# A change to a kernel

A Trainium2 kernel in raw Bass. Each change is traced through the code before it is run; then its result is given, and at the end why.

## The inputs

From the reference program:

~~~python
kernel_name = 'mk_vit_tower_d2_tok_img1024_r4_7f2948'
~~~

The reference program's inputs, by name, type and shape:

~~~text
x: float32 [8, 3, 256, 256]
L0_tok_scharr: float32 [2, 1, 3, 3]
L0_attn_w_qkv: float32 [256, 768]
L0_attn_b_qkv: float32 [768]
L0_attn_w_proj: float32 [256, 256]
L0_attn_b_proj: float32 [256]
L0_ffn_weight: float32 [256, 256]
L1_attn_W_qkv: float32 [768, 256]
L1_attn_b_qkv: float32 [768]
L1_attn_W_proj: float32 [256, 256]
L1_attn_b_proj: float32 [256]
L1_attn_proj_mat: float32 [64, 16]
L1_ffn_clip_x: float32 [1]
L1_ffn_clip_down: float32 [1]
L1_ffn_w_gate: float32 [704, 256]
L1_ffn_w_up: float32 [704, 256]
L1_ffn_w_down: float32 [256, 704]
~~~

## The kernel

This version passes the check below. Parts that the changes do not touch are left out, as marked.

~~~python
from contextlib import ExitStack
import concourse.bass as bass
from concourse import mybir
F32 = mybir.dt.float32
BF16 = mybir.dt.bfloat16
ALU = mybir.AluOpType
ACT = mybir.ActivationFunctionType
AX = mybir.AxisListType
RMAX = bass.bass_isa.ReduceOp.max
RADD = bass.bass_isa.ReduceOp.add
P = 128
IMG, CH, S, D = 8, 3, 256, 256
T = S // P
# ... lines 14 to 19 left out
MC = (HID + P - 1) // P
# ... lines 21 to 25 left out
GROUPS = 8
# ... lines 27 to 29 left out
GRAY = (0.2989, 0.587, 0.114)
# ... lines 31 to 42 left out
def later(b):
    return not (isinstance(b, int) and b == 0)
def present(i):
    return {k: not isinstance(i, int) or 0 <= i + k < IMG for k in range(-5, 6)}
def run_steps(engine, step, behind, ahead):
    for i in range(-ahead, behind + 1):
        step(i)
    with engine.Fori(behind + 1, IMG - ahead) as i:
        step(i)
    for i in range(IMG - ahead, IMG + behind):
        step(i)
def first(b):
    return isinstance(b, int) and b == 0
# ... lines 56 to 68 left out
def build(nc, x, scharr, w0, b0, wp0, bp0, wt, w1, b1, wp1, bp1, pm, clip_x, clip_d, wg, wu, wd, out):
    with ExitStack() as ctx:
# ... lines 71 to 81 left out
        scale = [sb(f"ffn_scale{i}", [P, MC]) for i in range(2)]
# ... lines 83 to 85 left out
        per_image_layers(nc, x, scharr, w0, b0, wp0, bp0, wt, w1, b1, wp1, bp1, pm, clip_x, clip_d, wg, wu, wd,
                         hall, xall, ident, identb, ones, small, stat, wT, wdT, scale, dcols, sig, xmaxs)
        gated_feed_forward(nc, hall, xall, ident, identb, small, stat, wT, wdT, scale, dcols, sig, xmaxs, out)
def per_image_layers(nc, x, scharr, w0, b0, wp0, bp0, wt, w1, b1, wp1, bp1, pm, clip_x, clip_d, wg, wu, wd,
                     hall, xall, ident, identb, ones, small, stat, wT, wdT, scale, dcols, sig, xmaxs):
    with ExitStack() as ctx:
# ... lines 92 to 95 left out
        def sem(name):
            return ctx.enter_context(nc.semaphore(name))
# ... lines 98 to 113 left out
        xin = sb("xin", [P, CH * T, D])
        gpad = sb("gpad", [P, T, D + 2])
# ... lines 116 to 119 left out
        h = [sb(f"h{i}", [P, T, D]) for i in range(3)]
        hb = [sb(f"hb{i}", [P, T, D]) for i in range(2)]
        bst = [sb(f"bst{i}", [P, T, 6]) for i in range(4)]
        mv = [sb(f"mv{i}", [P, T, 2]) for i in range(4)]
        vare = [sb(f"vare{i}", [P, T]) for i in range(4)]
        rstd = [sb(f"rstd{i}", [P, T]) for i in range(4)]
        fence = sb("fence", [P, 8])
        xn = [sb("xn_tokens", [P, T, D]), *[sb("xn", [P, T, D])] * 2]
        xt = sb("xt", [P, KC, S])
        qkf = [sb(f"qkf{i}", [P, 4, S]) for i in range(2)]
        parts = [sb(f"parts{i}", [P, PARTS, 4, S], BF16) for i in range(2)]
        qs0 = sb("qs0", [AUG, NH, S], BF16)
        ks0 = sb("ks0", [AUG, NH, S], BF16)
        qks1 = sb("qks1", [AUG, NH // 2, 2, 2, S], BF16)
        va = [sb(f"va{i}", [P, T, NH, VW]) for i in range(2)]
        negm = [sb(f"negm{i}", [P, T, NH]) for i in range(2)]
        negk = sb("negk", [P, T, NH])
        mres = [sb(f"mres{i}", [P, T, NH]) for i in range(2)]
        mpart = [sb(f"mpart{i}", [P, T, P // NH, NH], BF16) for i in range(2)]
        mt = [sb(f"mt{i}", [PARTS * NH, S], BF16) for i in range(2)]
        pt = sb("pt", [P, 4, 2, T, S])
        kp = sb("kp", [P, T, NH * NF])
        qp = sb("qp", [P, NH // 2, S])
        kvt = sb("kvt", [P, D])
        kvd = sb("kvd", [P, NH // 2, 2, VW])
        outt = sb("outt", [P, SLOTS * S])
# ... lines 146 to 152 stand in the diff
        qpb = qp[:].rearrange("p q s -> p (q s)").bitcast(BF16)
        wn = [ptf[:, i * MC * D:(i + 1) * MC * D].rearrange("p (m d) -> p m d", d=D) for i in range(2)]
        wdn = kpf[:, 0:KC * HID].rearrange("p (c n) -> p c n", c=KC)
        wq = [qpb[:, i * MC * D:(i + 1) * MC * D].rearrange("p (m d) -> p m d", d=D) for i in range(2)]
        wdq = outt[:].bitcast(BF16)[:, 0:KC * HID].rearrange("p (c n) -> p c n", c=KC)
        diag = kpf[:, KC * HID:KC * HID + KC * P].rearrange("p (c n) -> p c n", c=KC)
        winv = sb("ffn_winv", [P, 2 * MC + KC])
        dscale = sb("ffn_dscale", [P, KC])
        clip = sb("ffn_clip", [P, 2])
        w_rows = [P] * (MC - 1) + [HLAST]
        score = [psum(f"score{i}", [P, 2, 512]) for i in range(2)]
        heads_out = psum("heads_out", [P, 2, 512])
        bank = [psum(f"bank{i}", [P, 512]) for i in range(2)]
        o_slots = heads_out[:, :, :].rearrange("p a (b s) -> p (a b) s", b=2)
        o_view = heads_out[:, :, :].rearrange("p t (n e) -> p t n e", e=VW)
        score_b = [k[:, :, :].bitcast(BF16) for k in score]
        heads_b = heads_out[:, :, :].bitcast(BF16)
        places = [bank[0][:, :], bank[1][:, :], score[0], score[1], heads_out]
        def place(name):
            return places[PLACE[name]]
        max_ps = [(heads_out[:, 0, :] if PLACE[n] == 4 else place(n)).bitcast(BF16) for n in ("max0", "max1")]
        taps_in = sem("taps_in")
        qkv_in = sems("qkv_in", 2)
        square_in = sems("square_in", 2)
        misc_in = sem("misc_in")
        taps_zeros = sem("taps_zeros")
        row_zeros = sem("row_zeros")
        rows_in = sem("rows_in")
        diagonal_set = sem("diagonal_set")
        pad_zeros = sem("pad_zeros")
        consts = sem("consts")
        bands = sem("bands")
        ones_rows = sem("ones_rows")
        bias_scaled = sem("bias_scaled")
        tern_sum = sem("tern_sum")
        tern_mean = sem("tern_mean")
        tern_set = sem("tern_set")
        pm_split = sem("pm_split")
        pms_in = sem("pms_in")
        w8_in = sems("w8_in", 3)
        w8_rows = sem("w8_rows")
        w8_scaled = sems("w8_scaled", 3)
        w8_round = sems("w8_round", 3)
        w8_diag = sem("w8_diag")
        w8_ps = sem("w8_ps")
        w8_done = sem("w8_done")
        clip_exp = sem("clip_exp")
# ... lines 200 to 206 stand in the diff
        conv_ps = sem("conv_ps")
        edge_abs = sem("edge_abs")
        h0_done = sem("h0_done")
        stats = sems("stats", 4)
        aggr = sems("aggr", 4)
        rstd_done = sems("rstd_done", 4)
        ln_done = sems("ln_done", 4)
        xt_ps = sems("xt_ps", 3)
        xt_done = sems("xt_done", 3)
        qkv_ps = sems("qkv_ps", 2)
        qk_f32 = sems("qk_f32", 2)
        high = sems("high", 2)
        rest = sems("rest", 2)
        v_done = sems("v_done", 2)
        stack_in = sems("stack_in", 2)
        s_ps = sem("s_ps")
        smax = sems("smax", 2)
        msplit = sems("msplit", 2)
        mt_ps = sems("mt_ps", 2)
        mt_done = sems("mt_done", 2)
        mrow_in = sems("mrow_in", 2)
        st_ps = sem("st_ps")
        exp_done = sem("exp_done")
        pv_done = sem("pv_done")
        outt_done = sems("outt_done", 2)
        outb_ps = sems("outb_ps", 2)
# ... lines 233 to 257 left out
        def _(sp):
# ... lines 259 to 262 left out
            def load_x(b):
                if later(b):
                    sp.wait_ge(gray_done, b * 2)
                sp.dma_start(xin[:], x[b].rearrange("c (t p) w -> p (c t) w", p=P)).then_inc(x_in, 16)
            def write_padded(b):
                sp.wait_ge(gray_done, b * 2 + 2)
                sp.dma_start(padded[1:S + 1].rearrange("(t p) c -> p t c", p=P), gpad[:]).then_inc(padded_out, 16)
            def read_columns(b):
                sp.wait_ge(padded_out, b * 16 + 16)
                if first(b):
# ... lines 273 to 343 left out
            def step(i):
# ... lines 345 to 350 left out
                if here[3]:
                    write_padded(i + 3)
                    if first(i + 3):
# ... lines 354 to 359 left out
                if here[2]:
                    for pi in range(PARTS):
                        stack_part(i + 2, 0, pi)
                    if first(i + 2):
                        stack_projection()
                if here[3] and here[4] and not first(i + 3):
# ... lines 366 to 368 left out
            run_steps(nc.sync, step, 0, 4)
        @block.gpsimd
        def _(pool):
# ... lines 372 to 375 left out
            g.memset(gpad[:], 0.0).then_inc(pad_zeros, 1)
# ... lines 377 to 385 left out
                               (small[:, 2:4], -0.5), (small[:, 4:5], FEAT_EPS), (small[:, 5:6], ROUND),
                               (small[:, 6:7], -ROUND), (ones[:], 1.0),
                               (kvd[:], 0.0), (va[0][:, :, :, HD + 1:VW], 0.0), (va[1][:, :, :, HD + 1:VW], 0.0),
                               (va[0][:, :, :, HD:HD + 1], 1.0), (va[1][:, :, :, HD:HD + 1], 1.0),
                               (mpart[0][:], 0.0), (mpart[1][:], 0.0)):
                g.memset(dst, value).then_inc(consts, 1)
            pool.wait_ge(consts, N_CONST - 2)
            g.affine_select(out=ident[:], in_=ident[:], compare_op=ALU.not_equal, fill=1.0, base=0,
                            pattern=[[-1, P]], channel_multiplier=1).then_inc(consts, 1)
            pool.wait_ge(consts, N_CONST - 1)
            g.tensor_copy(identb[:], ident[:]).then_inc(consts, 1)
            pool.wait_ge(consts, N_CONST)
            g.memset(ks0[STACK:AUG], 1.0).then_inc(ones_rows, 1)
            pool.wait_ge(ones_rows, 1)
            g.memset(pms[STACK:AUG], 1.0).then_inc(ones_rows, 1)
            pool.wait_ge(ones_rows, 2)
            def rstd_of(b, k):
                pool.wait_ge(aggr[k], b * 2 + 2)
                g.tensor_tensor(vare[k][:], mv[k][:, :, 1], small[:, 0:2], ALU.add).then_inc(rstd_done[k], 1)
                pool.wait_ge(rstd_done[k], b * 2 + 1)
                g.tensor_tensor(rstd[k][:], vare[k][:], small[:, 2:4], ALU.pow).then_inc(rstd_done[k], 1)
            def add_bias(b, L, tokens_done):
                pool.wait_ge(tokens_done, b + 1)
                if first(b):
                    pool.wait_ge(square_in[L], N_SQUARE[L])
                if later(b):
# ... lines 412 to 417 stand in the diff
            def step(i):
                here = present(i)
                if here[0]:
                    add_bias(i, 0, h0_done)
                if here[-1]:
                    rstd_of(i - 1, 1)
                    rstd_of(i - 1, 2)
                if here[1]:
                    rstd_of(i + 1, 0)
                if here[-1]:
# ... lines 428 to 433 stand in the diff
            run_steps(nc.gpsimd, step, 2, 1)
        @block.vector
        def _(dve):
            v = nc.vector
            def make_bands():
                dve.wait_ge(diagonal_set, 5)
                dve.wait_ge(taps_zeros, 1)
                dve.wait_ge(taps_in, N_TAPS)
                for dy in range(3):
                    for o in range(2):
                        tap = taps[:, 3 * o + dy:3 * o + dy + 1]
                        band, mask = wconv[0:3 * STRIP, o, :], diagonal[:, dy:dy + STRIP]
                        if dy == 0:
                            v.tensor_scalar(band, mask, tap, None, ALU.mult).then_inc(bands, 1)
                        else:
                            v.scalar_tensor_tensor(band, mask, tap, band, ALU.mult, ALU.add).then_inc(bands, 1)
                    dve.wait_ge(bands, 2 * (dy + 1))
            def empty_rows():
                for k in range(2):
                    v.memset(wn[k][HLAST:P, MC - 1, :], 1.0).then_inc(w8_rows, 1)
                    v.memset(wT[k][:, :, HID:MC * P], 0.0).then_inc(w8_rows, 1)
                v.memset(wdT[HLAST:P, MC - 1, :], 0.0).then_inc(w8_rows, 1)
            def round_weights(k):
                w, q = ((wn[0], wq[0]), (wn[1], wq[1]), (wdn, wdq))[k]
                sc = (scale[0][:], scale[1][:], dscale[:])[k]
                n = KC if k == 2 else MC
                iv = winv[:, k * MC:k * MC + n]
                dve.wait_ge(w8_in[k], 16 if k == 2 else 32)
                if k == 0:
                    dve.wait_ge(w8_rows, 5)
                v.tensor_reduce(sc, w, AX.X, ALU.max, apply_absolute_value=True).then_inc(w8_scaled[k], 1)
                dve.wait_ge(w8_scaled[k], 1)
                v.tensor_scalar(sc, sc, 1.0 / QMAX, None, ALU.mult).then_inc(w8_scaled[k], 1)
                dve.wait_ge(w8_scaled[k], 2)
                v.reciprocal(iv, sc).then_inc(w8_scaled[k], 1)
                dve.wait_ge(w8_scaled[k], 3)
                for m in range(n):
                    v.tensor_scalar(w[:, m, :], w[:, m, :], iv[:, m:m + 1], ROUND, ALU.mult,
                                    ALU.add).then_inc(w8_scaled[k], 1)
                dve.wait_ge(w8_scaled[k], 3 + n)
                v.tensor_scalar(q, w, ROUND, None, ALU.subtract).then_inc(w8_round[k], 1)
                if k == 2:
                    for c in range(KC):
# ... lines 477 to 492 stand in the diff
                dve.wait_ge(edge_abs, b + 1)
                if later(b):
                    dve.wait_ge(hb_done[0], b)
                v.tensor_tensor(h[0][:], edge[:, 0], edge[:, 1], ALU.add).then_inc(h0_done, 1)
            def tokens_of(b, k, t):
                return h[k][:, t, :] if k < 3 else hall[:, b, t * D:(t + 1) * D]
            def norm_stats(b, k):
                src_done = (h0_done, h_add[0], h2_done, h_add[1])[k]
                dve.wait_ge(src_done, b + 1)
                if k == 3:
                    v.memset(fence[:, 4:5], 0.0)
                for t in range(T):
                    v.bn_stats(bst[k][:, t, :], tokens_of(b, k, t)).then_inc(stats[k], 1)
                dve.wait_ge(stats[k], b * 2 + 2)
                v.memset(fence[:, k:k + 1], 0.0)
                for t in range(T):
                    v.bn_aggr(mv[k][:, t, :], bst[k][:, t, :]).then_inc(aggr[k], 1)
            def norm_apply(b, k):
                dve.wait_ge(rstd_done[k], b * 2 + 2)
                for t in range(T):
                    dst = xn[k][:, t, :] if k < 3 else xall[:, b, t * D:(t + 1) * D]
                    v.tensor_scalar(dst, tokens_of(b, k, t), mv[k][:, t, 0:1], rstd[k][:, t:t + 1], ALU.subtract,
                                    ALU.mult).then_inc(ln_done[k], 1)
            def largest(b):
                dve.wait_ge(ln_done[3], b * 2 + 2)
                v.memset(fence[:, 5:6], 0.0)
                v.tensor_reduce(xmaxs[:, b, :], xall[:, b, :], AX.X, ALU.max,
                                apply_absolute_value=True).then_inc(xmax_done, 1)
            def values(b, L):
                if first(b):
# ... lines 523 to 526 left out
                v.tensor_tensor(va[L][:, :, :, 0:HD], src, bias, ALU.add).then_inc(v_done[L], 1)
# ... lines 528 to 536 left out
            def split_max(b, L):
                n, per = msplit[L], (GROUPS, T)[L]
                dve.wait_ge(smax[L], b * per + per)
                v.tensor_copy(mpart[L][:, :, 0, :], negm[L][:]).then_inc(n, 1)
                dve.wait_ge(n, b * 4 + 1)
                v.tensor_tensor(mres[L][:], negm[L][:], mpart[L][:, :, 0, :], ALU.subtract).then_inc(n, 1)
                dve.wait_ge(n, b * 4 + 2)
                v.tensor_copy(mpart[L][:, :, 1, :], mres[L][:]).then_inc(n, 1)
                dve.wait_ge(n, b * 4 + 3)
                v.tensor_tensor(mpart[L][:, :, 2, :], mres[L][:], mpart[L][:, :, 1, :],
                                ALU.subtract).then_inc(n, 1)
            def score_max(b, groups):
                for g in groups:
                    t, n = g // 4, 4 * (g % 4)
                    dve.wait_ge(s_ps, b * GROUPS + (g + 1))
# ... lines 552 to 555 left out
            def query_max(b, t):
                dve.wait_ge(f_ps, b * 4 + (t + 1))
                v.tensor_reduce(negm[1][:, t, :], feats[t], AX.X, ALU.max, negate=True).then_inc(smax[1], 1)
            def key_max(b, t):
# ... lines 560 to 562 left out
                v.tensor_tensor(kp[:, t, :].rearrange("p (n f) -> p n f", f=NF), feats[t],
                                negk[:, t, :].unsqueeze(2).to_broadcast([P, NH, NF]),
                                ALU.add).then_inc(ksub, 1)
# ... lines 566 to 571 left out
            def normalise(b, L):
                dve.wait_ge(outb_ps[L], b + 1)
                if L == 0:
                    v.reciprocal(rec[L][:], o_view[:, :, :, HD]).then_inc(rec_done[L], 1)
                else:
                    v.tensor_scalar(den[:], o_view[:, :, :, HD], DEN_EPS, None, ALU.add).then_inc(den_done, 1)
                    dve.wait_ge(den_done, b + 1)
                    v.reciprocal(rec[L][:], den[:]).then_inc(rec_done[L], 1)
                dve.wait_ge(rec_done[L], b + 1)
                v.tensor_tensor(ao[:].rearrange("p t (n e) -> p t n e", e=HD), o_view[:, :, :, 0:HD],
                                rec[L][:].unsqueeze(3).to_broadcast([P, T, NH, HD]),
                                ALU.mult).then_inc(norm_done[L], 1)
            def residual(b, L):
# ... lines 585 to 587 left out
                v.tensor_tensor(dst, place(f"proj{L}").rearrange("p (t d) -> p t d", t=T), hb[L][:], ALU.add).then_inc(h_add[L], 1)
            def ternary_residual(b):
                if later(b):
                    dve.wait_ge(hb_done[1], b)
                dve.wait_ge(ffn_ps, b + 1)
                v.tensor_tensor(h[2][:], place("ternary").rearrange("p (t d) -> p t d", t=T), h[1][:], ALU.add).then_inc(h2_done, 1)
            def scale_key_bias():
                dve.wait_ge(qkv_in[0], N_QKV)
                v.tensor_scalar(bqk[0][:, 2:4], bqk[0][:, 2:4], 0.25, None, ALU.mult).then_inc(bias_scaled, 1)
            def weights():
                dve.wait_ge(clip_exp, 1)
                v.tensor_scalar(clip[:], clip[:], 1.0, None, ALU.add).then_inc(clip_set, 1)
# ... lines 600 to 603 left out
                v.tensor_scalar(pmf[:], pmf[:], 0.5, None, ALU.mult).then_inc(n, 1)
# ... lines 605 to 613 left out
                v.tensor_reduce(stat[:, 4:5], wtern[:], AX.XY, ALU.add,
# ... lines 615 to 617 left out
                v.tensor_scalar(stat[:, 6:7], stat[:, 5:6], 1.0 / (D * D), TERN_EPS, ALU.mult, ALU.max).then_inc(n, 1)
# ... lines 619 to 621 left out
                v.tensor_scalar(wtern[:], wtern[:], stat[:, 7:8], ROUND, ALU.mult, ALU.add).then_inc(n, 1)
# ... lines 623 to 625 left out
                v.tensor_scalar(wtern[:], wtern[:], -1.0, stat[:, 6:7], ALU.max, ALU.mult).then_inc(n, 1)
            def step(i):
# ... lines 628 to 647 left out
                    norm_stats(i - 1, 2)
                if here[0]:
                    score_max(i, (4,))
                if here[-1]:
                    norm_apply(i - 1, 2)
                if here[0]:
                    score_max(i, (5, 6, 7))
                    split_max(i, 0)
                if here[1]:
                    tokens(i + 1)
                    norm_stats(i + 1, 0)
                if here[-2]:
                    normalise(i - 2, 1)
                if here[-1]:
                    split_high(i - 1, 1)
                if here[1]:
                    norm_apply(i + 1, 0)
                    if first(i + 1):
                        empty_rows()
                        round_weights(0)
                if here[-1]:
                    split_middle(i - 1, 1)
                    split_low(i - 1, 1)
                if here[-2]:
                    residual(i - 2, 1)
                    norm_stats(i - 2, 3)
# ... lines 674 to 681 stand in the diff
                    values(i - 1, 1)
                if here[1]:
                    split_high(i + 1, 0)
                    split_middle(i + 1, 0)
                    split_low(i + 1, 0)
                    if first(i + 1):
                        round_weights(1)
                        round_weights(2)
                        weights()
                if here[-1]:
                    query_max(i - 1, 0)
                    query_max(i - 1, 1)
                    split_max(i - 1, 1)
                if here[0]:
                    normalise(i, 0)
            run_steps(nc.vector, step, 2, 2)
# ... lines 698 to 708 stand in the diff
                act.wait_ge(conv_ps, b + 1)
                a.activation(edge.rearrange("p o t d -> p o (t d)"), place("edges")[:, :, :],
                             ACT.Abs, scale=0.5).then_inc(edge_abs, 1)
            def turned(b, k):
                if first(b) and k == 0:
                    act.wait_ge(consts, N_CONST)
                act.wait_ge(xt_ps[k], b + 1)
                a.activation(xt[:].rearrange("p c s -> p (c s)"), place(f"turn{k}"),
                             ACT.Copy).then_inc(xt_done[k], 1)
            def biased(b, L, qk):
                if first(b) and qk == 0:
                    act.wait_ge(qkv_in[L], N_QKV)
                    if L == 0:
                        act.wait_ge(bias_scaled, 1)
                act.wait_ge(qkv_ps[L], b * 3 + (qk + 1))
                for c in range(KC):
                    j = 2 * qk + c
                    a.activation(qkf[L][:, j, :], place(f"{'qk'[qk]}{L}")[:, c * S:(c + 1) * S], ACT.Identity,
                                 bias=bqk[L][:, j:j + 1],
                                 scale=0.25 if qk == 1 and L == 0 else 1.0).then_inc(qk_f32[L], 1)
            def high_parts(b, L):
                act.wait_ge(qk_f32[L], b * 4 + 4)
                if L == 0 and later(b):
                    act.wait_ge(st_ps, b * GROUPS)
                a.activation(parts[L][:, 0], qkf[L][:], ACT.Copy).then_inc(high[L], 1)
            def max_rows(b, L):
                act.wait_ge(mt_ps[L], b + 1)
                a.activation(mt[L][:], max_ps[L][0:PARTS * NH, 0:S], ACT.Copy).then_inc(mt_done[L], 1)
            def softmax_exp(b, groups):
                for g in groups:
                    act.wait_ge(st_ps, b * GROUPS + (g + 1))
                    if g >= 4:
                        act.wait_ge(pv_done, b * 4 + (g // 2 - 1))
                    a.activation(pt[:, g % 4].rearrange("p h t s -> p h (t s)"), score[g % 2][:, :, :],
                                 ACT.Exp).then_inc(exp_done, 1)
            def key_exp(b, g):
                act.wait_ge(ksub, b * 2 + (g + 1))
                a.activation(kp[:, g, :], kp[:, g, :], ACT.Exp, bias=small[:, 4:5]).then_inc(kexp, 1)
            def query_exp(b, g):
                act.wait_ge(qf_ps, b * 2 + (g + 1))
                a.activation(qp[:, 4 * g:4 * g + 4, :].rearrange("p q s -> p (q s)"),
                             score[g][:, :, :].rearrange("p a s -> p (a s)"), ACT.Exp,
                             bias=small[:, 4:5]).then_inc(qexp, 1)
            def key_values(b):
                act.wait_ge(kvt_ps, b + 1)
                a.activation(kvt[:], place("kv")[:, 0:D], ACT.Copy).then_inc(kvt_done, 1)
            def heads_to_sbuf(b, L):
                act.wait_ge(pv_done if L == 0 else o1_ps, b * 4 + 4 if L == 0 else b + 1)
                a.activation(outt[:], heads_out[:, :, :].rearrange("p a s -> p (a s)"),
                             ACT.Copy).then_inc(outt_done[L], 1)
            def clip_exponents():
                act.wait_ge(misc_in, N_MISC)
                a.activation(clip[:], stat[:, 0:2], ACT.Exp, scale=-1.0).then_inc(clip_exp, 1)
            def turned_weights():
                for k in range(2):
                    act.wait_ge(w8_ps, k + 1)
                    a.activation(wT[k][:, :, 0:HID], score_b[k][:, :, 0:HID], ACT.Copy).then_inc(w8_done, 1)
                act.wait_ge(w8_ps, 3)
                a.activation(wdT[:, 0:4, :].rearrange("p m d -> p (m d)"), heads_b[:, 0, :],
                             ACT.Copy).then_inc(w8_done, 1)
                a.activation(wdT[:, 4, :], heads_b[:, 1, 0:D], ACT.Copy).then_inc(w8_done, 1)
                a.activation(wdT[0:HLAST, 5, :], heads_b[0:HLAST, 1, D:2 * D], ACT.Copy).then_inc(w8_done, 1)
                act.wait_ge(w8_ps, 4)
                a.activation(dcols[:], bank[0][:, 0:D], ACT.Copy).then_inc(w8_done, 1)
            def heads_turned(b, L):
                act.wait_ge(at_ps[L], b + 1)
                a.activation(at[:].rearrange("p c s -> p (c s)"), place(f"heads{L}"), ACT.Copy).then_inc(at_done[L], 1)
            def step(i):
                here = present(i)
                if here[-1]:
                    softmax_exp(i - 1, range(0, 4))
# ... lines 780 to 786 stand in the diff
                    biased(i, 0, 0)
                if here[-1]:
                    softmax_exp(i - 1, (5,))
                if here[0]:
                    biased(i, 0, 1)
                    high_parts(i, 0)
                    if first(i):
                        clip_exponents()
                if here[-1]:
                    softmax_exp(i - 1, (6, 7))
                if here[-1]:
                    heads_to_sbuf(i - 1, 0)
                if here[-2]:
                    max_rows(i - 2, 1)
                if here[-1]:
                    heads_turned(i - 1, 0)
                if here[-2]:
                    key_exp(i - 2, 0)
                    key_exp(i - 2, 1)
                if here[1]:
                    edge_maps(i + 1)
                if here[0] and first(i):
                    turned_weights()
                if here[-1]:
                    turned(i - 1, 1)
                if here[-2]:
                    key_values(i - 2)
                    query_exp(i - 2, 0)
                    query_exp(i - 2, 1)
                if here[-1]:
                    turned(i - 1, 2)
                if here[-2]:
                    heads_to_sbuf(i - 2, 1)
                if here[-1]:
                    biased(i - 1, 1, 0)
                if here[0]:
                    max_rows(i, 0)
                if here[-1]:
                    biased(i - 1, 1, 1)
                    high_parts(i - 1, 1)
                if here[-2]:
                    heads_turned(i - 2, 1)
            run_steps(nc.scalar, step, 2, 1)
        @block.tensor
        def _(pe):
# ... lines 832 to 843 left out
            def conv(i, k, o):
                b, edges = i + k, place("edges")
                if o == 0:
                    fill("edges", i, edge_abs, 1, 1, -k)
                    pe.wait_ge(columns_in, b * N_COLS + N_COLS)
                    if first(b):
# ... lines 850 to 857 left out
            def turn_tokens(i, k, site):
                dst = fill(f"turn{site}", i, xt_done[site], 1, 1, -k)
                if first(i + k) and site == 0:
                    pe.wait_ge(consts, N_CONST)
                pe.wait_ge(ln_done[site], (i + k) * 2 + 2)
                turn(xn[site], dst).then_inc(xt_ps[site], 1)
            def queries_keys(i, k, L, qk):
                dst = fill(f"{'qk'[qk]}{L}", i, qk_f32[L], 4, 2 * qk + 2, -k)
                if qk == 0:
                    if first(i + k):
                        pe.wait_ge(qkv_in[L], N_QKV)
                    pe.wait_ge(xt_done[2 * L], i + k + 1)
                for c in range(KC):
                    for kc in range(KC):
                        col = (2 * qk + c) * P
                        last = mm(dst[:, c * S:(c + 1) * S], wqkv[L][:, kc, col:col + P], xt[:, kc, :],
                                  start=(kc == 0), stop=(kc == KC - 1))
                last.then_inc(qkv_ps[L], 1)
# ... lines 876 to 881 left out
            def value_product(i, k, L):
                dst = fill(f"v{L}", i, v_done[L], 1, 1, -k)
                square(dst, xt, wqkv[L][:, :, 2 * D:3 * D]).then_inc(qkv_ps[L], 1)
# ... lines 885 to 892 left out
            def row_scores(i, k, groups):
# ... lines 894 to 896 left out
                for g in groups:
                    t = g // 4
                    dst = scores[g % 2].fill(pe, i, smax[0], GROUPS, g + 1, -k)
# ... lines 900 to 904 left out
            def attend(i, k, r):
                b = i + k
                if r == 0:
                    pe.wait_ge(v_done[0], b + 1)
                    heads.fill(pe, i, outt_done[0], 1, 1, -k)
                pe.wait_ge(exp_done, b * GROUPS + (2 * r + 2))
                for kt in range(T):
                    for j in range(4):
                        g = 2 * r + j // 2
                        last = mm(o_slots[VW * j:VW * (j + 1), r, :], va[0][:, kt, 4 * r + j, :],
                                  pt[:, g % 4, j % 2, kt, :], start=(kt == 0), stop=(kt == T - 1))
                last.then_inc(pv_done, 1)
            def column_scores(i, k, groups):
                b = i + k
                if groups[0] == 0:
                    pe.wait_ge(mrow_in[0], b * 16 + 16)
                    if first(b):
                        pe.wait_ge(ones_rows, 2)
                for g in groups:
                    dst = scores[g % 2].fill(pe, i, exp_done, GROUPS, g + 1, -k)
# ... lines 925 to 929 left out
                    last.then_inc(st_ps, 1)
# ... lines 931 to 938 left out
            def features(i, k, qk, t):
                b = i + k
                if qk == 0 and t == 0:
                    pe.wait_ge(stack_in[1], b * N_STACK[1] + N_STACK[1])
                    if first(b):
# ... lines 944 to 990 left out
            def turn_normalised(i, k, L):
                dst = fill(f"heads{L}", i, at_done[L], 1, 1, -k)
                pe.wait_ge(norm_done[L], i + k + 1)
                turn(ao, dst).then_inc(at_ps[L], 1)
# ... lines 995 to 1003 left out
                dst = fill("ternary", i, h2_done, 1, 1, -k)
                pe.wait_ge(xt_done[1], b + 1)
                if isinstance(b, int) and b == 0:
                    pe.wait_ge(tern_set, 5)
                square(dst, xt, wtern).then_inc(ffn_ps, 1)
            def turn_weights(i):
                for k in range(2):
                    scores[k].fill(pe, i, w8_done, 0, k + 1, 0)
                    pe.wait_ge(w8_round[k], 1)
                    for kc in range(KC):
                        for m, n in enumerate(w_rows):
                            last = tr(score_b[k][:, kc, m * P:m * P + n], wq[k][0:n, m, kc * P:(kc + 1) * P],
                                      identb[0:n, 0:n])
                    last.then_inc(w8_ps, 1)
                heads.fill(pe, i, w8_done, 0, 5, 0)
                pe.wait_ge(w8_round[2], 1)
                for m, n in enumerate(w_rows):
                    for kc in range(KC):
                        col = (m % 4) * D + kc * P
                        last = tr(heads_b[0:n, m // 4, col:col + P], wdq[:, kc, m * P:m * P + n], identb[:])
                last.then_inc(w8_ps, 1)
                buffers[0].fill(pe, i, w8_done, 0, 6, 0)
                pe.wait_ge(w8_diag, KC)
                for kc in range(KC):
                    last = mm(bank[0][:, kc * P:(kc + 1) * P], ones[:], diag[:, kc, :], start=True, stop=True)
                last.then_inc(w8_ps, 1)
            def step(i):
                here = present(i)
                if here[-1]:
                    column_scores(i, -1, (2, 3))
                if here[0]:
                    turn_tokens(i, 0, 0)
                if here[-1]:
                    attend(i, -1, 0)
                    column_scores(i, -1, (4,))
                if here[0]:
                    queries_keys(i, 0, 0, 0)
                if here[-1]:
                    column_scores(i, -1, (5,))
                    attend(i, -1, 1)
                if here[0]:
                    queries_keys(i, 0, 0, 1)
                if here[-1]:
                    column_scores(i, -1, (6, 7))
                    attend(i, -1, 2)
                if here[0]:
                    value_product(i, 0, 0)
                if here[-1]:
                    attend(i, -1, 3)
                if here[-2]:
                    features(i, -2, 0, 0)
                    features(i, -2, 0, 1)
                if here[-1]:
                    turn_heads(i, -1, 0)
                if here[-2]:
                    features(i, -2, 1, 0)
                    turn_max(i, -2, 1)
                if here[-1]:
                    turn_normalised(i, -1, 0)
                if here[-2]:
                    features(i, -2, 1, 1)
                if here[-1]:
                    project(i, -1, 0)
                if here[1]:
                    conv(i, 1, 0)
                if here[1]:
                    conv(i, 1, 1)
                if here[0] and first(i):
                    turn_weights(i)
                if here[0]:
                    row_scores(i, 0, (0, 1))
                if here[-1]:
                    turn_tokens(i, -1, 1)
                if here[-2]:
                    key_values(i, -2)
                if here[0]:
                    row_scores(i, 0, (2, 3))
                if here[-1]:
                    ternary(i, -1)
                if here[-2]:
                    query_features(i, -2, 0)
                    turn_key_values(i, -2)
                    query_features(i, -2, 1)
# ... lines 1087 to 1090 left out
                if here[-1]:
                    turn_tokens(i, -1, 2)
                if here[0]:
                    row_scores(i, 0, (6, 7))
                if here[-1]:
                    queries_keys(i, -1, 1, 0)
                    queries_keys(i, -1, 1, 1)
# ... lines 1098 to 1101 left out
                if here[-1]:
                    value_product(i, -1, 1)
# ... lines 1104 to 1111 left out
            run_steps(nc.tensor, step, 2, 1)
def gated_feed_forward(nc, hres, xall, ident, identb, small, stat, wT, wdT, scale, dcols, sig, xmaxs, out):
    with ExitStack() as ctx:
# ... lines 1115 to 1118 left out
        def sem(name):
            return ctx.enter_context(nc.semaphore(name))
# ... lines 1121 to 1185 left out
        def _(pool):
            g = nc.gpsimd
            def hidden(c):
                for j, m in enumerate(POOL_UNITS):
                    pool.wait_ge(up_copied, c * NPU + (j + 1))
                    g.tensor_tensor(hid[:, c, m * CTOK:(m + 1) * CTOK], pool_gate[:, j, :], pool_up[:, j, :],
                                    ALU.mult).then_inc(pool_hid, 1)
# ... lines 1193 to 1195 left out
            for b in range(IMG):
                pool.wait_ge(scaled, b + 1)
                g.tensor_tensor(hres[:, b, :], tmp[:, b % 2].rearrange("p t d -> p (t d)"), hres[:, b, :],
                                ALU.add).then_inc(out_done, 1)
        @block.scalar
        def _(act):
            a = nc.scalar
            def copy_turned(c):
                act.wait_ge(xqt_ps, c + 1)
                a.activation(xqT[:, c, :], turned_ps[c % 2], ACT.Copy).then_inc(xqt_done, 1)
            def hidden(c, between=None):
                for m in range(MC):
# ... lines 1208 to 1210 left out
                    if m in POOL_UNITS:
                        j = POOL_UNITS.index(m)
                        if later(c):
                            act.wait_ge(pool_hid, c * NPU + (j + 1 - NPU))
                        a.activation(pool_gate[:, j, :], gu[m % GU][:, 0, :], ACT.Silu,
                                     scale=scale_x[0][:, m:m + 1]).then_inc(pool_silu, 1)
                        a.activation(pool_up[:, j, :], gu[m % GU][:, 1, :], ACT.Copy,
                                     scale=scale_x[1][:, m:m + 1]).then_inc(up_copied, 1)
                    else:
                        a.activation(act_gate[:, m % GU, :], gu[m % GU][:, 0, :], ACT.Silu,
                                     scale=scale_x[0][:, m:m + 1]).then_inc(silu, 1)
# ... lines 1222 to 1237 left out
        def _(dve):
            v = nc.vector
            def scales(k):
# ... lines 1241 to 1243 left out
                v.tensor_scalar(stat[:, 16 + k:17 + k], stat[:, 10 + k:11 + k], sig[:, k:k + 1], 1.0 / QMAX,
                                ALU.mult, ALU.mult).then_inc(stat_set, 1)
# ... lines 1246 to 1250 left out
            def round_input(c):
                v.tensor_scalar(yx[:], x_chunks[:, c, :], stat[:, 14:15], ROUND, ALU.mult, ALU.add).then_inc(x_round, 1)
# ... lines 1253 to 1258 left out
            for i in range(2):
                v.tensor_scalar(scale_x[i][:], scale[i][:], stat[:, 16:17], None, ALU.mult).then_inc(x_scales, 1)
# ... lines 1261 to 1270 left out
            def hidden(c, between=None):
                for j, m in enumerate(DVE_UNITS):
                    if m == 2 and later(c):
# ... lines 1274 to 1279 left out
                    v.scalar_tensor_tensor(hid[:, c, m * CTOK:(m + 1) * CTOK], gu[m % GU][:, 1, :],
                                           scale_x[1][:, m:m + 1], act_gate[:, m % GU, :], ALU.mult,
                                           ALU.mult).then_inc(hid_done, 1)
            def scale_hidden(c, k):
                if c > 0:
                    dve.wait_ge(h_round, c * 2 + (k - 1))
                v.tensor_scalar(yh[:, k, :], hid[:, c, k * HALF:(k + 1) * HALF], stat[:, 15:16], ROUND,
                                ALU.mult, ALU.add).then_inc(h_scaled, 1)
# ... lines 1288 to 1293 left out
            def output(c, j):
# ... lines 1295 to 1297 left out
                v.tensor_tensor(tmp[:, j], down_of[c % 2][j].rearrange("p (t d) -> p t d", t=2),
                                dcols_h[:].unsqueeze(1).to_broadcast([P, 2, D]), ALU.mult).then_inc(scaled, 1)
# ... lines 1300 to 1308 left out
            v.tensor_scalar(dcols_h[:], dcols[:], stat[:, 17:18], None, ALU.mult).then_inc(dcols_set, 1)
# ... lines 1310 to 1320 left out
        def _(pe):
# ... lines 1322 to 1337 left out
            def hidden(c, first=False):
                for m in range(MC):
                    if not (first and m < GU):
                        up_read(c, m - GU)
                    if first and m in BETWEEN:
# ... lines 1343 to 1399 left out
~~~

## The check

Each version is built for the chip and then run in the instruction-level simulator with its race detector on. The run must end, and the outputs must be finite and agree with the reference within bounds. A version can fail by a data race, a semaphore race, a deadlock, NaN or inf, wrong values, a read of memory that it has not written, or a refusal by the build. The simulator fills memory that was never written with NaN and refuses most reads of bytes that still belong to an earlier tile.

## Change 1, to the kernel above

~~~diff
--- before.py
+++ after.py
@@ -146,7 +146,6 @@
         den = sb("den", [P, T, NH])
         rec = [sb(f"rec{i}", [P, T, NH]) for i in range(2)]
         ao = sb("ao", [P, T, D])
-        gray_r = ao
         at = sb("at", [P, KC, S])
         ptf = pt[:].rearrange("p g h t s -> p (g h t s)")
         kpf = kp[:].rearrange("p t n -> p (t n)")
@@ -200,7 +199,7 @@
         clip_set = sem("clip_set")
         xmax_done = sem("xmax_done")
         x_in = sem("x_in")
-        gray_red_done = sem("gray_red_done")
+        gray_scaled = sem("gray_scaled")
         gray_done = sem("gray_done")
         padded_out = sem("padded_out")
         columns_in = sem("columns_in")
@@ -412,6 +411,12 @@
                     pool.wait_ge(h_add[L], b)
                 g.tensor_tensor(hb[L][:], h[2 * L][:], bproj[L][:].unsqueeze(1).to_broadcast([P, T, D]),
                                 ALU.add).then_inc(hb_done[L], 1)
+            def gray(b):
+                pool.wait_ge(gray_scaled, b * CH + CH)
+                g.tensor_tensor(xin[:, 0:2, :], xin[:, 0:2, :], xin[:, 2:4, :], ALU.add).then_inc(gray_done, 1)
+                pool.wait_ge(gray_done, b * 2 + 1)
+                pool.wait_ge(padded_out, b * 16)
+                g.tensor_tensor(gpad[:, :, 1:D + 1], xin[:, 0:2, :], xin[:, 4:6, :], ALU.add).then_inc(gray_done, 1)
             def ternary_mean():
                 pool.wait_ge(tern_sum, 1)
                 g.partition_all_reduce(stat[:, 5:6], stat[:, 4:5], P, RADD).then_inc(tern_mean, 1)
@@ -428,6 +433,8 @@
                     add_bias(i - 1, 1, h2_done)
                 if here[-2]:
                     rstd_of(i - 2, 3)
+                if here[2]:
+                    gray(i + 2)
                 if here[1]:
                     if first(i + 1):
                         ternary_mean()
@@ -477,16 +484,11 @@
                         v.tensor_scalar(diag[:, c, :], ident[:], dscale[:, c:c + 1], None,
                                         ALU.mult).then_inc(w8_diag, 1)
             def gray(b):
-                if first(b):
-                    dve.wait_ge(pad_zeros, 1)
-                if later(b):
-                    dve.wait_ge(padded_out, b * 16)
-                dve.wait_ge(gray_red_done, b + 1)
-                v.scalar_tensor_tensor(gray_r[:], xin[:, 2:4, :], GRAY[1], gray_r[:], ALU.mult,
-                                       ALU.add).then_inc(gray_done, 1)
-                dve.wait_ge(gray_done, b * 2 + 1)
-                v.scalar_tensor_tensor(gpad[:, :, 1:D + 1], xin[:, 4:6, :], GRAY[2], gray_r[:], ALU.mult,
-                                       ALU.add).then_inc(gray_done, 1)
+                dve.wait_ge(pad_zeros, 1)
+                dve.wait_ge(gray_scaled, CH)
+                v.tensor_tensor(xin[:, 0:2, :], xin[:, 0:2, :], xin[:, 2:4, :], ALU.add).then_inc(gray_done, 1)
+                dve.wait_ge(gray_done, 1)
+                v.tensor_tensor(gpad[:, :, 1:D + 1], xin[:, 0:2, :], xin[:, 4:6, :], ALU.add).then_inc(gray_done, 1)
             def tokens(b):
                 if first(b):
                     dve.wait_ge(consts, N_CONST)
@@ -674,8 +676,8 @@
                     norm_apply(i - 2, 3)
                     largest(i - 2)
                 if here[2]:
-                    gray(i + 2)
                     if first(i + 2):
+                        gray(i + 2)
                         make_bands()
                         scale_key_bias()
                 if here[-1]:
@@ -698,11 +700,11 @@
         @block.scalar
         def _(act):
             a = nc.scalar
-            def gray_red(b):
+            def gray_scale(b):
                 act.wait_ge(x_in, b * 16 + 16)
-                if later(b):
-                    act.wait_ge(gray_done, b * 2)
-                a.activation(gray_r[:], xin[:, 0:2, :], ACT.Copy, scale=GRAY[0]).then_inc(gray_red_done, 1)
+                for c in range(CH):
+                    plane = xin[:, c * T:c * T + T, :]
+                    a.activation(plane, plane, ACT.Copy, scale=GRAY[c]).then_inc(gray_scaled, 1)
             def edge_maps(b):
                 if later(b):
                     act.wait_ge(h0_done, b)
@@ -780,7 +782,7 @@
                 if here[0]:
                     turned(i, 0)
                 if here[1]:
-                    gray_red(i + 1)
+                    gray_scale(i + 1)
                 if here[-1]:
                     softmax_exp(i - 1, (4,))
                 if here[0]:
~~~

### Trace

1. The hunks in diff order.
 - Hunk 1 drops the alias `gray_r = ao`, an SBUF name of shape [P, T, D].
 - Hunk 2 renames semaphore `gray_red_done` to `gray_scaled`.
 - Hunk 3 adds a GpSimd `gray(b)` over `xin` and `gpad`, with `gray_scaled`, `gray_done` and `padded_out`.
 - Hunk 4 calls it in the GpSimd step under `here[2]` as `gray(i + 2)`.
 - Hunk 5 turns the VectorE `gray` into a version for image 0 with constant thresholds.
 - Hunk 6 calls that one only when `first(i + 2)`.
 - Hunk 7 replaces `gray_red` by `gray_scale`: three in-place ACTIVATE copies over `xin`, incrementing `gray_scaled` three times.
 - Hunk 8 calls it at `gray_scale(i + 1)`.

2. The alias. `gray_r` was scratch in `ao`, and all its printed users are replaced. `ao` is still written by `normalise` and read by `turn_normalised`. Did the removed waits order `ao`? `normalise` waits `outb_ps[L]` for the next heads turn. The Trainium skill states that MATMULs start and complete in program order, so that wait also covers the earlier `turn_normalised` reads on the same queue. This closes.

3. Image 0. The VectorE loop is `run_steps(nc.vector, step, 2, 2)`, which starts at i=-2, where `first(i + 2)` holds. The ScalarE loop is `run_steps(nc.scalar, step, 2, 1)`, which starts at i=-1 and runs `gray_scale(0)`: it waits `x_in` 16 and makes three increments, so `gray_scaled` is 3. VectorE waits `gray_scaled` at CH, which is 3 (IMG, CH, S, D = 8, 3, 256, 256), then adds planes 0:2 and 2:4, waits `gray_done` at 1, and adds 4:6 into `gpad`, giving `gray_done` 2. `pad_zeros` is waited first, so the memset of `gpad` is finished. This image is right.

4. Image 1, the handover to GpSimd. The GpSimd loop is `run_steps(nc.gpsimd, step, 2, 1)`, whose first trip is i=-1, so `here[2]` gives `gray(1)`. It waits `gray_scaled` at 1*3+3 = 6. Could GpSimd's increments mix with VectorE's on `gray_done`? `gray_scale(1)` waits `x_in` 32, and `load_x(1)` waits `gray_done` 2, so both VectorE increments precede any GpSimd one. The next wait, `b * 2 + 1`, is 3 and is met only by GpSimd's first add. There is no semaphore race.

5. Bytes of `xin` and `gpad` for image 1. `load_x(b)` waits `gray_done` at 2b, so the previous image's last reads are complete before the DMA writes. The three ACTIVATEs touch disjoint planes (2 of the 6 rows each), and the adder waits for all three. The second add reads the first add's result after a completion wait. `gpad` is written only after `padded_out` at b*16 = 16, by which time the DMA out of image 0 has read it. Operands are SBUF only, so the GpSimd ban on PSUM is not touched. The sum scales each plane by GRAY[0], GRAY[1] and GRAY[2] before adding, the same value up to rounding.

6. Does the new wait in the GpSimd queue form a cycle at the start? At i=-1 the queue runs `rstd_of(0, 0)`, then `gray(1)`, then `ternary_mean()`. `gray(1)` needs ScalarE's step 0, where `turned(0, 0)` stands before `gray_scale(1)`. `turned(0, 0)` needs `xt_ps[0]`, hence `ln_done[0]`, hence `rstd_done[0]`, which GpSimd has already issued. VectorE's `norm_apply(0, 0)` also precedes `weights()`, which relies on `tern_mean`. No cycle.

7. A middle trip, i=3. GpSimd runs `add_bias(3, 0)`, `rstd_of(2, 1)`, `rstd_of(2, 2)`, `rstd_of(4, 0)`, `add_bias(2, 1)`, `rstd_of(1, 3)`, then `gray(5)`, waiting `gray_scaled` 18. ScalarE produces it in its step 4 after `softmax_exp(3, range(0, 4))` and `turned(4, 0)`. The latter needs `rstd_of(4, 0)`, issued before `gray(5)`. The printed dependencies reaching that point do not need GpSimd's step 4. The position of `load_x` in the SP step is among the lines left out.

8. The last trips. How far ahead may a step look inside the hardware loop? `run_steps` issues `range(-ahead, behind + 1)`, then `engine.Fori(behind + 1, IMG - ahead)`, then `range(IMG - ahead, IMG + behind)`. For GpSimd, behind=2 and ahead=1: the prefix is i=-1,0,1,2, the loop is i=3..6, and the suffix is 7,8,9. The suffix starting at `IMG - ahead` shows that the loop end is exclusive.

9. What filters images in the loop? `present` returns `not isinstance(i, int) or 0 <= i + k < IMG`. In the loop `i` is a runtime value, so `here[2]` is True on every trip. That is safe for VectorE, whose ahead is 2: its loop ends at i=5 and i+2=7. GpSimd's ahead is still 1, and the `run_steps(nc.gpsimd, step, 2, 1)` line is outside every hunk. At i=6 it therefore executes `gray(8)`, an image that does not exist.

10. The value awaited there. `gray(8)` begins with `pool.wait_ge(gray_scaled, b * CH + CH)`, which is 8*3+3 = 27. The only increments of `gray_scaled` are in `gray_scale`. ScalarE's loop is `run_steps(nc.scalar, step, 2, 1)` with `gray_scale(i + 1)`: i=-1..6 give images 0..7, and at i=7 `here[1]` is False. The total is 8*3 = 24, so 27 is never reached.

11. Could anything skip or satisfy this wait? There is no condition on `b` in GpSimd's `gray`, and no other increment of the semaphore is added. Images 1..7 are served at GpSimd trips i=-1..5, so the i=6 trip is a surplus one. GpSimd stops there, and `add_bias(7, 0)` and `rstd_of(6, 1)` of step 7 are never issued; VectorE then stalls at `dve.wait_ge(rstd_done[k], b * 2 + 2)` for image 6, and the rest of the tower follows. The surplus adds never execute, so they cause no wrong values before the hang.

12. Weighing. The handover, the in-place scaling and the buffer reuse close on `gray_done`, `gray_scaled` and `padded_out`. The unmatched wait of 27 against a maximum of 24 occurs on every schedule and nothing printed fails before it. The forecast is a hang at GpSimd's loop trip i=6, on the phantom image 8.

Verdict before the run: it deadlocks (chance of passing: 3 in 100).

### Result

The version deadlocked.

~~~text
DeadlockException: Deadlock detected!
simulate(): machine quiescent with 32 timeline(s) still parked — deadlock:
  core 0 I-1358: parked on SemWait { wait: SyncWait { sync_type: semaphore, id: 153, ant_name: Some("rstd_done1"), wait_mode: sem_ge_imm, wait_value: Some(14), wait_reg: None }, receive_overhead_ns: 7 }
  core 0 I-1915: parked on SemWait { wait: SyncWait { sync_type: semaphore, id: 161, ant_name: Some("xt_ps1"), wait_mode: sem_ge_imm, wait_value: Some(7), wait_reg: None }, receive_overhead_ns: 8 }
[cut]
~~~

## Trying a fix

Steps 9 and 10 found it: `gray(8)` parks GpSimd. The message's `rstd_done1` at 14 is VectorE's `norm_apply(6, 1)`; `xt_ps1` at 7 is ScalarE's `turned(6, 1)`. GpSimd needs ahead 2, with image 0 left to VectorE.

~~~diff
--- before.py
+++ after.py
@@ -434,10 +434,10 @@
                 if here[-2]:
                     rstd_of(i - 2, 3)
-                if here[2]:
+                if here[2] and not first(i + 2):
                     gray(i + 2)
                 if here[1]:
                     if first(i + 1):
                         ternary_mean()
-            run_steps(nc.gpsimd, step, 2, 1)
+            run_steps(nc.gpsimd, step, 2, 2)
         @block.vector
         def _(dve):
~~~

The loop now covers i=3..5 and ends with `gray(7)`; at i=6, now unrolled, `here[2]` is False. The added trip i=-2 does nothing, because the guard skips image 0. GpSimd's order of work for real images is unchanged, and `gray_scaled` ends at 24. The remaining risk is in the tail or the feed-forward block, which the hang hid, and in the rounding of the prescaled planes. Both look small. Chance of passing: 92 in 100.

The patched version passed the check.

The pass confirms that no wait outlasts its increments and that nothing later in the tail or the feed-forward block fails the check; the patched version was not run on a chip. The patch cures the fault and keeps the whole change. It gives up no printed overlap: one trip moves from the hardware loop to unrolled code. The bound and the guard were run together, so the need for the guard rests on the code.

## Why change 1 failed

The rule comes from `run_steps` and `present`: inside the hardware loop `i` is a runtime value and every presence test is True, so the largest look-ahead of an engine's step must not exceed the `ahead` given to `run_steps`. Before the change GpSimd looked ahead by 1 with an `ahead` of 1, and `gray(i + 2)` stood in VectorE's step, whose `ahead` is 2.

A chip would be harmed too: the Trainium skill's page on debugging hangs lists unsatisfiable semaphore waits as a cause (not run).

The trace in hindsight. The trace's forecast was right, and steps 8 to 10 decided it. Step 11 also named the first visible victim, VectorE waiting on `rstd_done` for image 6.

Step 2 leans on left-out lines for where `outb_ps` is incremented, step 6 on left-out lines of `weights` for its use of `tern_mean`, and step 7 leaves the position of `load_x` open. The stall at image 6 means the startup and middle trips did get through, which supports steps 6 and 7. The patched version keeps `gray_r` dropped, so its pass agrees with step 2, though a pass in the simulator does not test each link of that argument.

To carry over. When a call such as `gray(i + 2)` moves to another engine's software-pipelined loop, check that engine's own `ahead`: a presence test that is always True for a runtime index cannot stop the last trip from waiting on an image that does not exist.
